# A change to a kernel

A Trainium2 kernel in raw Bass. Each change is traced through the code before it is run; then its result is given, and at the end why.

## The inputs

From the reference program:

~~~python
kernel_name = 'mk_seq_preln_d1_jaxref_r4_96f8ed'
_drawn_inputs = setup_inputs
def setup_inputs(seed: int=0):
    np.random.seed(seed)
    _w = jnp.asarray
    def _L0_attn_setup():
        import jax, jax.numpy as jnp
        import numpy as np
        B, T, D = (2, 512, 256)
        H = 16
        HD = D // H
        WINDOW = 128
        N_GLOBAL = 1
        SCALE = 1.0 / np.sqrt(HD)
        def _attend_mask(T):
            idx = jnp.arange(T)
            dist = jnp.abs(idx[:, None] - idx[None, :])
            attend = dist <= WINDOW
            glb = idx < N_GLOBAL
            attend = attend | glb[:, None] | glb[None, :]
            return attend
        key = jax.random.key(seed)
        ks = jax.random.split(key, 5)
        scale_w = 1.0 / np.sqrt(D)
        return {'x': jax.random.normal(ks[0], (B, T, D), dtype=jnp.float32), 'Wq': jax.random.normal(ks[1], (D, D), dtype=jnp.float32) * scale_w, 'Wk': jax.random.normal(ks[2], (D, D), dtype=jnp.float32) * scale_w, 'Wv': jax.random.normal(ks[3], (D, D), dtype=jnp.float32) * scale_w, 'Wo': jax.random.normal(ks[4], (D, D), dtype=jnp.float32) * scale_w}
    _L0_attn_in = _L0_attn_setup()
    def _L0_ffn_setup():
        import jax, jax.numpy as jnp
        import numpy as np
        def _bitlinear(x, w_latent):
            scale = jax.lax.stop_gradient(jnp.clip(jnp.mean(jnp.abs(w_latent), axis=1, keepdims=True), 1e-05, None))
            tern = jnp.clip(jnp.round(w_latent / scale), -1.0, 1.0)
            w = w_latent + jax.lax.stop_gradient(tern - w_latent)
            return x @ (w * scale).T
        key = jax.random.key(seed)
        ks = jax.random.split(key, 6)
        dim, hidden, rank = (256, 1024, 16)
        B, S = (4, 1024)
        x = jax.random.normal(ks[0], (B, S, dim), dtype=jnp.float32)
        w_fc = 0.02 * jax.random.normal(ks[1], (hidden, dim), dtype=jnp.float32)
        w_proj = 0.02 * jax.random.normal(ks[2], (dim, hidden), dtype=jnp.float32)
        u = 0.02 * jax.random.normal(ks[3], (hidden, rank), dtype=jnp.float32)
        v = 0.02 * jax.random.normal(ks[4], (rank, dim), dtype=jnp.float32)
        fast_b = jax.random.normal(ks[5], (rank, rank), dtype=jnp.float32)
        gate = jnp.float32(0.05)
        return {'x': x, 'fast_b': fast_b, 'w_fc': w_fc, 'w_proj': w_proj, 'u': u, 'v': v, 'gate': gate}
    _L0_ffn_in = _L0_ffn_setup()
    _d = {'L0_attn_x': _L0_attn_in['x'], 'L0_attn_Wq': _L0_attn_in['Wq'], 'L0_attn_Wk': _L0_attn_in['Wk'], 'L0_attn_Wv': _L0_attn_in['Wv'], 'L0_attn_Wo': _L0_attn_in['Wo'], 'L0_ffn_fast_b': _L0_ffn_in['fast_b'], 'L0_ffn_w_fc': _L0_ffn_in['w_fc'], 'L0_ffn_w_proj': _L0_ffn_in['w_proj'], 'L0_ffn_u': _L0_ffn_in['u'], 'L0_ffn_v': _L0_ffn_in['v'], 'L0_ffn_gate': _L0_ffn_in['gate']}
    _x0 = _d['L0_attn_x']
    _d['L0_attn_x'] = jax.random.normal(jax.random.fold_in(jax.random.key(seed), 1), (4, 2048, 256), dtype=_x0.dtype)
    del _x0
    return _d
def setup_inputs(seed=0):
    import zlib
    import numpy as np
    out = dict(_drawn_inputs(seed))
    spreads = {}
    factors = {'L0_ffn_fast_b': 8.0, 'L0_ffn_u': 8.0, 'L0_ffn_v': 8.0}
    for name, (base, spread) in spreads.items():
        noise = np.random.default_rng([zlib.crc32(name.encode()), seed]).standard_normal(out[name].shape)
        drawn = base * np.exp(spread * noise) if base else spread * noise
        out[name] = jnp.asarray(drawn.astype(out[name].dtype))
    for name, factor in factors.items():
        out[name] = (out[name] * factor).astype(out[name].dtype)
    return out
~~~

## The kernel

This version passes the check below. Parts that the changes do not touch are left out, as marked.

~~~python
from contextlib import ExitStack
import numpy as np
import concourse.bass as bass
from concourse import mybir
ACT = mybir.ActivationFunctionType
ALU = mybir.AluOpType
AX = mybir.AxisListType
F32 = mybir.dt.float32
F32R = mybir.dt.float32r
BF16 = mybir.dt.bfloat16
P = 128
B, T, D = 4, 2048, 256
H, HD = 16, 16
HID = 1024
RANK = 16
MH = HID // P
N = B * T
KT = D // P
GT = 512
TB = GT // P
G = N // GT
GB = T // GT
VW = HD + 1
# ... lines 24 to 26 left out
NEG = -3.0e38
TWO_ONES = float(np.array([0x3F803F80], np.uint32).view(np.float32)[0])
DMA = 16
HIGH, MID, LOW = 0, 1, 2
PLACE = ({HIGH: 0, MID: 1, LOW: 2}, {LOW: 0, MID: 1, HIGH: 2})
PARTS = 3
SLOTS = 6
SINGLES = ((MID, HIGH, HIGH), (HIGH, MID, HIGH))
SLOT_ROWS = SLOTS * HD
SHIFT_ROWS = 3
NQ = 4
UPG = H // NQ
UNITS = G * UPG
# ... lines 40 to 45 stand in the diff
WINDOW = 3 * KPITCH
class Group:
    def __init__(self, g):
        self.g, self.par, self.half = g, g % 2, g // 2
        self.ring, self.turn = g % 4, g // 4
        self.batch, self.of_batch = g // GB, g % GB
# ... lines 52 to 59 left out
def identity(pool, tile, sem):
    pool.memset(tile, 1.0).then_inc(sem, 1)
    pool.wait_ge(sem, 1)
    pool.affine_select(out=tile, in_=tile, compare_op=ALU.is_equal, fill=0.0, base=0,
                       pattern=[[-1, P]], channel_multiplier=1).then_inc(sem, 1)
class Norm:
    def __init__(self, nc, ctx, name, outer=None, powers=0):
        self.powers = powers
        def sb(n, shape):
            return ctx.enter_context(nc.sbuf_tensor(f"{name}_{n}", shape, F32))
        self.name = name
        self.stats = sb("stats", [P, TB, 6])
        self.mv = sb("meanvar", [P, 2, TB, 2])
        self.ve = sb("var_eps", [P, 2, TB])
        self.sd = sb("stddev", [P, 2, TB])
        self.r0 = sb("rstd_first", [P, TB])
        self.t0 = sb("newton", [P, TB])
        self.rs = sb("rstd", [P, 2, TB])
        self.exponent = sb("exponent", [P, TB])
        self.shift = sb("shift", [P, 2, TB])
        self.eps = sb("eps", [P, 1])
        self.s_step, self.s_sd, self.s_back, self.s_shift, self.s_scaled, self.s_power = (
            (outer or ctx).enter_context(nc.semaphore(f"{name}_{n}")) for n in ("step", "sd", "back", "shift", "scaled", "power"))
# ... lines 83 to 92 left out
    def spread(self, v, q):
        par, base = q.par, q.g * 3
        v.wait_ge(self.s_step, base + 1)
# ... lines 96 to 103 left out
    def rstd(self, v, q):
        par, base = q.par, q.g * 5
# ... lines 106 to 143 left out
    def factor_begin(self, v, q):
        base = q.g * 3
        v.wait_ge(self.s_sd, q.g + 1)
        v.reciprocal(self.r0[:], self.sd[:, q.par, :]).then_inc(self.s_back, 1)
        v.wait_ge(self.s_back, base + 1)
        v.scalar_tensor_tensor(out=self.t0[:], in0=self.mv[:, q.par, :, 1], scalar=EPS, in1=self.r0[:],
                               op0=ALU.add, op1=ALU.mult).then_inc(self.s_back, 1)
    def factor_end(self, v, q):
        base = q.g * 3
        v.wait_ge(self.s_back, base + 2)
        v.scalar_tensor_tensor(out=self.t0[:], in0=self.t0[:], scalar=-0.5, in1=self.r0[:],
                               op0=ALU.mult, op1=ALU.mult).then_inc(self.s_back, 1)
        v.wait_ge(self.s_back, base + 3)
# ... lines 157 to 181 left out
        ins = pe.matmul(out, lhs_lo[k], rhs_hi[k], start=False, stop=(k == n - 1))
    return ins
def block_mask(pool, tile, groups, size, base, sem, value=1.0):
# ... lines 185 to 187 left out
    pool.affine_select(out=tile, in_=tile, compare_op=ALU.is_ge, fill=0.0, base=base,
                       pattern=[[-size, groups]], channel_multiplier=1).then_inc(sem[0], 1)
    pool.wait_ge(sem[0], start + 2)
# ... lines 191 to 197 stand in the diff
            return ctx.enter_context(nc.sbuf_tensor(f"p_{name}", shape, dt))
        def sem(name):
            return ctx.enter_context(nc.semaphore(f"p_{name}"))
# ... lines 201 to 207 stand in the diff
        wv_hi = sb("wv_hi", [P, B, KT, D + H], F32R)
        wv_lo = sb("wv_lo", [P, B, KT, D + H], F32R)
# ... lines 210 to 214 left out
        x0_t = sb("x0_t", [P, KT, B])
        head_of = sb("head_of", [P, KT, H])
# ... lines 217 to 225 stand in the diff
        seq_of = sb("seq_of", [P, B])
        ones = sb("ones", [P, P])
        m_tok, m_neg, m_diag = sb("m_tok", [P, B * H]), sb("m_neg", [B * H, 1]), sb("m_diag", [B * H, B * H])
# ... lines 229 to 235 stand in the diff
        c_bank = x0_bank[:, P:2 * P]
        turn_bank, over_bank, sum_bank, total_bank = banks[0], banks[1], banks[2], banks[3]
        norm = Norm(nc, ctx, "n1")
        weights.begin(nc, ctx, ident, ones, (qk_bank[2], qk_bank[3], v_bank[0], v_bank[1]))
        s_w, s_id, s_ones = sem("weights_in"), sem("ident"), sem("ones")
# ... lines 241 to 245 left out
        s_qk, s_v = sem("qk"), sem("v")
        s_high, s_rest, s_mid, s_low, s_vout = (
            sem("high"), sem("rest"), sem("mid"), sem("low"), sem("v_out"))
# ... lines 249 to 255 stand in the diff
        v_of = va[:].rearrange("p (b n) e -> p b n e", b=B)
        s0_of = v_of[:, :, :, VROW:VROW + H]
        LN, LF, LT, LP = 1, 2, 3, 4
        def part_of(q, u, part):
            place = PLACE[u // KT][part]
# ... lines 261 to 267 left out
        def _(sp):
            sp.dma_start(x0[:], x[:, 0:1, :].rearrange("b a d -> (b a) d")).then_inc(s_x0, DMA)
            for w in range(3):
                sp.dma_start(w_in[:, w], attn_w[w].rearrange("(m p) k -> p m k", p=P)).then_inc(s_w, DMA)
            def body(at):
# ... lines 273 to 277 left out
                if q := at(LP):
# ... lines 279 to 284 left out
                    for m in range(KT):
                        rows = k_dram[bass.ds(q.g, 1), 2 * m:2 * m + 2].rearrange("a i d s h t -> (a i d) s h t")
                        sp.wait_ge(s_gap, q.g * KT + m + 1)
                        for place in range(PARTS):
                            sp.dma_start(rows[:, place], k_parts[:, q.par, m, place]).then_inc(s_kout[q.par], DMA)
                    sp.wait_ge(s_vout, q.g * TB + TB)
# ... lines 291 to 303 stand in the diff
            count = [s_mask, 0]
            for k in range(KT):
                block_mask(pool, head_of[:, k, :], H, HD, k * P, count, QSCALE)
            pool.memset(va[:, :, 0:VROW].rearrange("p n (h e) -> p n h e", e=VW)[:, :, :, HD:VW], 1.0
                        ).then_inc(s_ones, 1)
# ... lines 309 to 314 left out
            for b in range(B):
                pool.affine_select(out=own[:], in_=own[:], compare_op=ALU.not_equal, fill=1.0, base=-QR * b,
                                   pattern=[[-1, H], [0, VW]], channel_multiplier=1).then_inc(s_mask, 1)
# ... lines 318 to 324 left out
            def body(at):
                if q := at(LP):
                    for u in range(2 * KT):
# ... lines 328 to 335 left out
                        if q.of_batch == 0:
                            wait(pool, s_gap, (q.g - 1) * KT + m + 1)
                            pool.tensor_tensor(key0[:, m, :], keys[:, :, 0, 1], one[:], ALU.mult).then_inc(s_key0, 1)
                            pool.wait_ge(s_key0, q.batch * KT + m + 1)
                        pool.tensor_tensor(keys[:, :, :, 0], key0[:, m, :].unsqueeze(2).broadcast_to([P, PARTS, TB]),
# ... lines 341 to 346 stand in the diff
            for w in range(3):
                pe.wait_ge(s_w, 3 * DMA)
                for k in range(KT):
                    for m in range(KT):
                        ins = pe.transpose(w_bank[w][:, k * D + m * P:k * D + m * P + P],
                                           w_in[:, w, m, k * P:k * P + P], ident[:])
# ... lines 353 to 364 left out
            def wv(tile, q):
# ... lines 366 to 530 left out
        def _(dve):
# ... lines 532 to 648 left out
            dve.scalar_tensor_tensor(out=picked[:].rearrange("p h e -> p (h e)"), in0=sum_bank[:, 0:VROW],
                                     scalar=rden[:, 0:1], in1=own[:].rearrange("p h e -> p (h e)"),
                                     op0=ALU.mult, op1=ALU.mult).then_inc(s_rv, 2)
            dve.wait_ge(s_rpe, 4)
            dve.tensor_copy(row[:], total_bank[0:B, 0:VROW].rearrange("b (h e) -> b h e", h=H)[:, :, 0:HD]
                            ).then_inc(s_rv, 1)
class Unit:
    def __init__(self, n):
        self.n, self.i = n, n % UPB
        self.gi, self.hq, self.batch = self.i // UPG, n % UPG, n // UPB
        self.g, self.gpar = n // UPG, n // UPG % 2
        self.p0, self.q, self.upar, self.uhalf = n % P0_BUFS, n % Q_BUFS, n % 2, n // 2
        self.ghalf = self.g // 2
# ... lines 662 to 667 left out
HEAD_COLS = 3 * GT
CUT_AHEAD, CUT_BEHIND, CUT_STEP = 0, 2, 3
# ... lines 670 to 672 left out
TILES = NQ * TB
# ... lines 674 to 679 left out
L_MAX, L_SHIFT, L_SCORE, L_SUM, L_OUT = 2, 3, 4, 5, 6
# ... lines 681 to 687 left out
class Weights:
    def __init__(self, nc, outer, wo, fast_b, w_fc, w_proj, u, v, gate):
        def sem(name):
            return outer.enter_context(nc.semaphore(f"w_{name}"))
        with ExitStack() as place:
            def sb(name, shape, dt=F32R):
                return place.enter_context(nc.sbuf_tensor(f"w_{name}", shape, dt))
            self.w1_t, self.w2_t = sb("w1_t", [P, KT, HID]), sb("w2_t", [P, MH, D])
            self.wo_hi, self.wo_lo = sb("wo_hi", [P, KT, D]), sb("wo_lo", [P, KT, D])
            self.u_t, self.v_t = sb("u_t", [P, HID]), sb("v_t", [P, KT, 2, P])
            self.mag_row, self.mag = sb("mag_row", [P, 2 * D], F32), sb("mag", [P, MH], F32)
        self.words = 4 * KT * HID // 2 + 2 * KT * D + HID + 2 * KT * P + 2 * D + MH
        self.wo, self.fast_b, self.w_fc, self.w_proj, self.u, self.v, self.gate = wo, fast_b, w_fc, w_proj, u, v, gate
        self.s_in, self.s_w1in, self.s_w2in = sem("in"), sem("w1_in"), sem("w2_in")
        self.s_dve, self.s_low, self.s_tern1, self.s_tern2 = sem("vector"), sem("below"), sem("tern1"), sem("tern2")
        self.s_pt, self.s_pc, self.s_lo = sem("turned"), sem("copied"), sem("low")
# ... lines 704 to 721 stand in the diff
    SMALL = 5
    def load(self, sp, g):
        with self.nc.allow_non_contiguous_dma(reason="16 by 16, turned"):
            if g == 2:
                sp.dma_start(self.w1_in[:], self.w_fc.rearrange("(m p) k -> p m k", p=P)).then_inc(self.s_w1in, DMA)
            if g == 4:
                sp.dma_start(self.u_in[:], self.u.rearrange("(m p) r -> p m r", p=P)).then_inc(self.s_in, DMA)
                sp.dma_start(self.v_in[:], self.v).then_inc(self.s_in, DMA)
                sp.dma_start(self.gate_c[:], self.gate.rearrange("(a b) -> a b", a=1).to_broadcast((P, 1))
                             ).then_inc(self.s_in, DMA)
                sp.dma_start(self.wo_in[:], self.wo.rearrange("(m p) k -> p m k", p=P)).then_inc(self.s_in, DMA)
                sp.dma_start(self.fb_t[:], self.fast_b.rearrange("a b -> b a")).then_inc(self.s_in, DMA)
            if g == 7:
                sp.dma_start(self.w2_in[:], self.w_proj.rearrange("(m p) k -> p m k", p=P)).then_inc(self.s_w2in, DMA)
# ... lines 736 to 738 left out
    def dve_part(self, dve, i):
# ... lines 740 to 744 left out
        elif i == self.U:
# ... lines 746 to 750 left out
            dve.tensor_copy(self.u_hi[:], self.u_div[:]).then_inc(self.s_u, 1)
# ... lines 752 to 828 left out
    def pe_w1(self, pe, n):
        k, c = divmod(n, 2)
        pe.wait_ge(self.s_tern1, MH)
# ... lines 832 to 865 left out
    def act_w1(self, act, n):
        k, c = n // 2, n % 2 * GT
        act.wait_ge(self.s_pt, 3 + n)
        act.activation(self.w1_t[:, k, c:c + GT], self.ring[(2 + n) % 4][:], ACT.Copy).then_inc(self.s_pc, 1)
    def act_u(self, act, n):
        act.wait_ge(self.s_pt, 7 + n)
        act.activation(self.u_t[:, n * GT:(n + 1) * GT], self.ring[2 + n][:], ACT.Copy).then_inc(self.s_pc, 1)
# ... lines 873 to 875 left out
                       ).then_inc(self.s_pc, 1)
    def act_mag(self, act):
# ... lines 878 to 893 stand in the diff
            self.x_rows = over("x", [P, 4, TB, D])
            over("fill1", [P, fill])
            self.xt_hi, self.xt_lo = over("xt_hi", [P, 2, KT, GT], F32R), over("xt_lo", [P, 2, KT, GT], F32R)
# ... lines 897 to 909 stand in the diff
        self.sums = sb("sums", [P, 2, GT])
        self.turned = sb("turned", [P, 2, TB, NQ, VW])
        self.p0 = sb("p0", [P, P0_BUFS, NQ, TB])
        self.t0 = sb("key0_part", [P, 3, TB, NQ, HD])
# ... lines 914 to 919 stand in the diff
        self.sum_bank, self.turn = self.banks[4], self.banks[5:8]
        self.s_score, self.s_exp, self.s_sum, self.s_sumout, self.s_s_read, self.s_tile_read = (
# ... lines 922 to 927 stand in the diff
            ins = pe.transpose(self.turn[TURN_OF_S % TURN_BANKS][:, t * P:t * P + P],
                               self.sums[:, u.upar, t * P:t * P + P], self.ident[:])
        ins.then_inc(self.s_s, 1)
    def act_sums_read(self, act, u):
# ... lines 932 to 934 left out
        act.activation(self.turned[:, u.upar],
                       self.turn[TURN_OF_S % TURN_BANKS][:].rearrange("p (t h e) -> p t h e", t=TB, h=NQ)
                       [:, :, :, 0:VW], ACT.Copy).then_inc(self.s_s_read, 1)
# ... lines 938 to 940 left out
def stage_attend(nc, outer, block, q_dram, k_dram, va_dram, o_dram, sh, feed):
    with ExitStack() as ctx:
        def sb(name, shape, dt=F32):
            return ctx.enter_context(nc.sbuf_tensor(f"a_{name}", shape, dt))
        def sem(name):
            return outer.enter_context(nc.semaphore(f"a_{name}"))
        kt, qw, ident, sums, turned, p0, t0, den, rden, num, ob = (
# ... lines 948 to 954 stand in the diff
        d0 = sb("d0", [P, 2, TILES])
        rest = sb("neg_rest", [TILES, P])
# ... lines 957 to 965 stand in the diff
        s_tile_read, s_s_read, s_score, s_exp, s_sum, s_sumout, s_out = (
            sh.s_tile_read, sh.s_s_read, sh.s_score, sh.s_exp, sh.s_sum, sh.s_sumout, sh.s_out)
        s_s, s_den, s_rden, s_num = sh.s_s, sh.s_den, sh.s_rden, sh.s_num
        s_high, s_rest, s_mid, s_low = sem("m_high"), sem("m_rest"), sem("m_mid"), sem("m_low")
        s_d0, s_p0 = sem("d0"), sem("p0")
# ... lines 971 to 980 stand in the diff
            start = (gi * TB + t - 1) * KPITCH
            return start, max(0, -start), min(WINDOW, KROW - start)
        def window(gi):
            return (1 if gi == 0 else 0), (TB + 1 if gi == GB - 1 else TB + 2)
# ... lines 985 to 1002 stand in the diff
                    for part, ready in ((HIGH, s_high), (MID, s_mid), (LOW, s_low)):
                        sp.wait_ge(ready, u.n + 1)
                        row = qw[u.q][SLOT_ROWS + part:SLOT_ROWS + part + 1, :, :]
                        sp.dma_start(row.rearrange("s h (t q) -> s (h t) q", q=P),
                                     shift[:, u.upar, part, :]).then_inc(s_row[u.upar], DMA)
                if (u := at(L_SHIFT)) and u.hq == 0:
                    wait(sp, s_sum, u.n - UPG)
                    lo, hi = window(u.gi)
                    sp.dma_start(vw[:, u.gpar, lo:hi, :],
                                 va_dram[bass.ds(u.g * GT + (lo - 1) * P, (hi - lo) * P), :]
                                 .rearrange("(w p) n -> p w n", p=P)).then_inc(s_v[u.gpar], DMA)
                if (u := at(L_SHIFT)) and u.gi == 0:
                    wait(sp, s_t0, u.n - UPG + 1)
                    cols = slice(u.hq * NQ * VW, (u.hq + 1) * NQ * VW)
# ... lines 1017 to 1022 stand in the diff
                if (u := at(L_OUT)) and u.hq == UPG - 1 and u.n < UNITS - 1:
                    sp.wait_ge(s_o, u.n + 1)
                    dst = o_dram[bass.ds(u.g * GT, GT), :].rearrange("(t p) d -> p t d", p=P)
                    if u.gi == 0:
                        sp.dma_start(dst[1:P, 0], ob[1:P, u.gpar, 0]).then_inc(s_out[u.gpar], DMA)
                        sp.dma_start(dst[:, 1:TB], ob[:, u.gpar, 1:TB]).then_inc(s_out[u.gpar], DMA)
                    else:
                        sp.dma_start(dst, ob[:, u.gpar]).then_inc(s_out[u.gpar], DMA)
# ... lines 1031 to 1055 stand in the diff
                    pool.wait_ge(s_exp, u.n * CHUNKS + (half + 1) * CHUNKS // 2)
                first, sign = ((CUT_AHEAD, 1), (CUT_BEHIND, -1))[side]
                blocks = pe_w[:, u.upar].rearrange("p (a c q) -> p a c q", a=2, q=P)[:, half, first::CUT_STEP, :]
                pool.affine_select(out=blocks, in_=blocks, compare_op=ALU.is_ge, fill=0.0, base=0,
                                   pattern=[[0, NQ // 2 * HEAD_COLS // P // CUT_STEP], [sign, P]],
                                   channel_multiplier=-sign).then_inc(s_cut, 1)
            def body(at):
                um, us, uo = at(L_SHIFT), at(L_SCORE), at(L_OUT)
                if um:
                    pool.wait_ge(s_mid, um.n + 1)
                    pool.tensor_tensor(shift[:, um.upar, LOW, :], rest[:], shift[:, um.upar, MID, :], ALU.subtract
                                       ).then_inc(s_low, 1)
                    pool.wait_ge(s_tile_read, um.n * TILES + TILES)
                    wait(pool, s_p0, um.n - 1)
# ... lines 1070 to 1077 left out
                if us:
                    pool.wait_ge(s_p0, us.n + 1)
                    if us.gi == 0:
                        pool.tensor_tensor(p0[:, us.p0], p0[:, us.p0], gate0[:], ALU.mult).then_inc(s_gate, 1)
                        pool.wait_ge(s_gate, us.batch * UPG + us.hq + 1)
                        pool.wait_ge(s_v0[us.hq], (us.batch + 1) * DMA)
                    wait(pool, s_num, us.n - 2)
# ... lines 1085 to 1104 left out
                if us:
                    cut(us, 0, 1)
                    cut(us, 1, 0)
                    cut(us, 1, 1)
# ... lines 1109 to 1116 stand in the diff
                    before = k - TURN_BANKS
                    if before == TURN_OF_M and um:
                        pe.wait_ge(s_rest, um.n + 1)
                    elif before == TURN_OF_S and uo:
                        pe.wait_ge(s_s_read, uo.n + 1)
                    elif before < 0:
                        if ux:
                            wait(pe, s_tile_read, (ux.n - 1) * TILES + TILE_OF_TURN[before + TURNS] + 1)
                    elif ux:
                        tile = TILE_OF_TURN.get(before, TILE_OF_TURN.get(before - TURN_BANKS, -1))
                        wait(pe, s_tile_read, ux.n * TILES + tile + 1)
                    else:
                        pe.wait_ge(s_tile_read, UNITS * TILES)
                def maxima_turned():
# ... lines 1131 to 1136 stand in the diff
                    if uo:
                        bank_read(TURN_OF_S)
                        sh.pe_sums_turned(pe, uo)
                def max_tile(j):
# ... lines 1141 to 1147 stand in the diff
                    pe.matmul(turn[TURN_OF_TILE[j] % TURN_BANKS][:, lo:hi],
                              qw[ux.q][0:SLOT_ROWS, h, t * P:t * P + P],
                              kt[ux.hq][0:SLOT_ROWS, h, start + lo:start + hi], start=True, stop=True
                              ).then_inc(s_tile, 1)
                def score_bank(n):
                    if not us:
# ... lines 1154 to 1159 stand in the diff
                    if n % 2 == 0:
                        wait(pe, s_exp, us.n * CHUNKS + c - 1)
                    h, third = n // 3, n % 3
                    tiles = [x for x in SCORE_TILES if x[0] == third and in_group(us.gi, x[2])]
# ... lines 1164 to 1171 left out
                def sum_block(o):
# ... lines 1173 to 1175 left out
                    if o == 0:
                        pe.wait_ge(s_cut, up.n * 4 + 4)
                        wait(pe, s_sumout, up.n)
                        if up.hq == 0:
                            pe.wait_ge(s_v[up.gpar], (up.ghalf + 1) * DMA)
# ... lines 1181 to 1213 left out
        def _(act):
            def body(at):
                us, um, uo = at(L_SCORE), at(L_SHIFT), at(L_OUT)
                if uo:
                    act.wait_ge(s_sum, uo.n + 1)
                    wait(act, s_s, uo.n - 1)
                    act.activation(sums[:, uo.upar, :], sum_bank[:], ACT.Copy).then_inc(s_sumout, 1)
                if um:
                    act.wait_ge(s_m, um.n + 1)
                    wait(act, s_row[um.upar], um.uhalf * DMA * SHIFT_ROWS)
# ... lines 1224 to 1227 left out
                for c in range(CHUNKS):
                    if us:
                        act.wait_ge(s_score, us.n * CHUNKS + c + 1)
                        if c == 0:
                            wait(act, s_sum, us.n - 1)
# ... lines 1233 to 1236 left out
                    if um and c == 1:
                        act.wait_ge(s_rest, um.n + 1)
                        act.activation(shift[:, um.upar, MID, :], rest[:], ACT.Copy).then_inc(s_mid, 1)
                    if um and c == 4:
                        act.wait_ge(s_d0, um.n + 1)
                        wait(act, s_den, um.n + 1 - P0_BUFS)
                        act.activation(p0[:, um.p0].rearrange("p h t -> p (h t)"), d0[:, um.upar, :], ACT.Exp
                                       ).then_inc(s_p0, 1)
                if uo and uo.n == UNITS - 2:
                    feed.act_norm_high(act, Group(0))
# ... lines 1247 to 1259 stand in the diff
                    if um and j == 2:
                        dve.wait_ge(s_high, um.n + 1)
                        wait(dve, s_low, um.n)
                        dve.scalar_tensor_tensor(out=rest[:], in0=turn[TURN_OF_M % TURN_BANKS][0:TILES, 0:P], scalar=-1.0,
                                                 in1=shift[:, um.upar, HIGH, :], op0=ALU.mult, op1=ALU.subtract
                                                 ).then_inc(s_rest, 1)
                    if ux:
# ... lines 1267 to 1269 left out
                        if j == 0:
                            wait(dve, s_d0, ux.n - 1)
                        dve.wait_ge(s_tile, ux.n * TILES + j + 1)
                        dve.tensor_tensor_reduce(
                            out=masked[:, ux.upar, h, t:t + hi - lo], in0=bank[:, lo:hi],
                            in1=band[:, lo:hi], scale=1.0, scalar=NEG, op0=ALU.add, op1=ALU.max,
                            accum_out=mx[:, ux.hq, c:c + 1]).then_inc(s_tile_read, 1)
                    if um and um.n == UNITS - 1 and j == 4:
                        feed.dve_o_high(dve, Group(0))
                        feed.dve_o_low(dve, Group(0))
                    if uo and uo.n == UNITS - 3 and j == 4:
                        feed.dve_x1(dve, Group(0))
# ... lines 1282 to 1287 stand in the diff
                    feed.dve_scale(dve, Group(0), range(TB))
                    feed.dve_norm_low(dve, Group(0))
# ... lines 1290 to 1292 left out
class Feed:
    def __init__(self, nc, ctx, x, o_dram, sh, weights, out):
        def sem(name):
            return ctx.enter_context(nc.semaphore(f"f_{name}"))
        self.sh, self.w = sh, weights
        self.scaled = ctx.enter_context(nc.sbuf_tensor("f_scaled", [P, 2, 2 * D], F32))
        self.norm = Norm(nc, ctx, "n2", powers=1)
        banks = sh.banks
        self.t_bank, self.a_bank, self.h_bank, self.y_bank = banks[5:7], banks[0:2], banks[2:4], (banks[4], banks[7])
        self.o_dram = o_dram
        self.x_v = x.rearrange("b (g t p) d -> (b g) p t d", t=TB, p=P)
        self.out_v = out.rearrange("b (g t p) d -> (b g) p t d", t=TB, p=P)
        self.s_oin, self.s_xin = [sem("o_in0"), sem("o_in1")], [sem(f"x_in{i}") for i in range(4)]
        self.s_ot, self.s_oth, self.s_otc, self.s_a, self.s_x1 = (
            sem("o_turned"), sem("o_high"), sem("o_low"), sem("attn"), sem("x1"))
        self.s_xt, self.s_hi, self.s_lo = sem("xn_turned"), sem("xt_hi"), sem("xt_lo")
        self.s_h, self.s_r, self.s_sq, self.s_r2hi, self.s_r2lo = (
            sem("hidden"), sem("relu"), sem("square"), sem("square_hi"), sem("square_lo"))
        self.s_z, self.s_zhi, self.s_zlo = sem("z"), sem("z_high"), sem("z_low")
        self.s_y, self.s_yc, self.s_fin = sem("y"), sem("y_scaled"), sem("final")
        self.s_out = [sem(f"out{i}") for i in range(4)]
# ... lines 1314 to 1318 left out
        sh = self.sh
# ... lines 1320 to 1337 left out
        sh = self.sh
# ... lines 1339 to 1369 left out
    def pe_attention(self, pe, q):
        w, sh = self.w, self.sh
# ... lines 1372 to 1374 left out
        for c in range(2):
            wait(pe, self.s_x1, (q.g - 1) * 2 + c + 1)
            for t in range(2):
                part = slice((2 * c + t) * P, (2 * c + t + 1) * P)
# ... lines 1379 to 1383 left out
        w, sh = self.w, self.sh
# ... lines 1385 to 1400 left out
    def pe_output(self, pe, q, j):
        sh = self.sh
# ... lines 1403 to 1406 left out
        for c in range(2):
            if j == 0:
                wait(pe, self.s_yc, (q.g - 1) * 2 + c + 1)
            for t in range(2):
                part, y = slice((2 * c + t) * P, (2 * c + t + 1) * P), self.y_bank[c][:, t * D:t * D + D]
# ... lines 1412 to 1431 left out
        sh = self.sh
# ... lines 1433 to 1440 left out
        sh = self.sh
# ... lines 1442 to 1470 left out
    def dve_z_low(self, dve, q):
        part = slice(2 * 32, 2 * 32 + RANK)
# ... lines 1473 to 1476 left out
        sh = self.sh
# ... lines 1478 to 1491 left out
    sh, norm = feed.sh, feed.norm
# ... lines 1493 to 1594 left out
def layer(nc, x, wq, wk, wv, wo, fast_b, w_fc, w_proj, u, v, gate, out):
    q_dram = nc.dram_tensor("q_parts", [G, UPG, HD, PARTS, NQ, GT], BF16, kind="Internal").ap()
    k_dram = nc.dram_tensor("k_parts", [G, UPG, HD, PARTS, NQ, KGT], BF16, kind="Internal").ap()
# ... lines 1598 to 1607 stand in the diff
        stage_feed(block, feed)
_INS = ["x", "Wq", "Wk", "Wv", "Wo", "fast_b", "w_fc", "w_proj", "u", "v", "gate"]
def kernel(**inputs):
# ... lines 1611 to 1625 left out
~~~

## The check

Each version is built for the chip and then run in the instruction-level simulator with its race detector on. The run must end, and the outputs must be finite and agree with the reference within bounds. A version can fail by a data race, a semaphore race, a deadlock, NaN or inf, wrong values, a read of memory that it has not written, or a refusal by the build. The simulator fills memory that was never written with NaN and refuses most reads of bytes that still belong to an earlier tile.

## Change 1, to the kernel above

~~~diff
--- before.py
+++ after.py
@@ -40,6 +40,7 @@
 UPB = GB * UPG
 P0_BUFS = 2 * UPG
 Q_BUFS = 6
+PRELOADED = 2
 KPITCH = P + 1
 KGT = TB * KPITCH
 KROW = T // P * KPITCH
@@ -191,7 +192,7 @@
     pool.affine_select(out=tile, in_=tile, compare_op=ALU.is_ge, fill=0.0, base=size - 1 - base,
                        pattern=[[size, groups]], channel_multiplier=-1).then_inc(sem[0], 1)
     sem[1] = start + 3
-def stage_project(nc, x, attn_w, q_dram, k_dram, va_dram, o_dram, weights):
+def stage_project(nc, x, attn_w, q_dram, k_dram, va_dram, o_dram, weights, sh):
     NB, QR, VS = T // P, 32, VROW + VW
     with ExitStack() as ctx:
         def sb(name, shape, dt=F32):
@@ -201,7 +202,6 @@
         xb = sb("x", [P, 4, TB, D])
         xn = sb("xn", [P, 2, TB, D])
         xt_hi = sb("xt_hi", [P, 2, KT, GT], F32R)
-        ident = sb("ident", [P, P])
         w_in = sb("w_in", [P, 3, KT, D])
         wt_hi = sb("wt_hi", [P, 2, KT, D], F32R)
         wt_lo = sb("wt_lo", [P, 2, KT, D], F32R)
@@ -217,9 +217,11 @@
         q0 = sb("q0", [P, KT, B])
         q0_d = sb("q0_diag", [P, KT, B, H])
         xt_lo = sb("xt_lo", [P, 2, KT, GT], F32R)
+        rest = sb("rest", [P, 2 * KT, GT])
+        weights.begin_early(nc, ctx)
+        ident = sb("ident", [P, P])
         q_parts = sb("q_parts", [P, 2, KT, PARTS, GT], BF16)
         k_parts = sb("k_parts", [P, 2, KT, PARTS, KGT], BF16)
-        rest = sb("rest", [P, 2 * KT, GT])
         key0, one = sb("key0", [P, KT, PARTS], BF16), sb("one", [P, PARTS], BF16)
         va = sb("va", [P, N // P, VS])
         own = sb("own", [P, H, VW])
@@ -229,7 +231,7 @@
         w0 = sb("w0", [P, B, NB, H])
         rden = sb("rden", [P, 1])
         picked = sb("picked", [P, H, VW])
-        row = sb("row", [B, H, HD])
+        row, s_row = sh.row, sh.s_row0
         banks = [ctx.enter_context(nc.psum_tensor(f"p_bank{i}", [P, GT], F32)) for i in range(8)]
         t_bank, qk_bank, v_bank = banks[0:2], banks[2:6], banks[6:8]
         w_bank, x0_bank = (banks[2], banks[4], banks[6]), banks[7]
@@ -249,7 +251,7 @@
         s_gap, s_key0, s_one = sem("gap"), sem("key0"), sem("one")
         s_qout, s_kout, s_vstored = [sem("q_out0"), sem("q_out1")], [sem("k_out0"), sem("k_out1")], sem("v_stored")
         s_mask = sem("mask")
-        s_rv, s_rpe, s_rexp, s_row = sem("row_vector"), sem("row_tensor"), sem("row_exp"), sem("row_out")
+        s_rv, s_rpe, s_rexp = sem("row_vector"), sem("row_tensor"), sem("row_exp")
         STORES = PARTS * KT
         MASKS = 3 * KT + 3 + 1 + B
         x_v = x.rearrange("b (g t p) d -> (b g) p t d", t=TB, p=P)
@@ -291,13 +293,15 @@
                     sp.dma_start(va_dram[bass.ds(q.g * GT, GT), :].rearrange("(t p) n -> p t n", p=P),
                                  va[:, bass.ds(q.g * TB, TB), 0:VROW]).then_inc(s_vstored, DMA)
             sweep(body, LP)
+            sp.wait_ge(s_v, G * TB)
+            for n in range(PRELOADED):
+                sh.load_unit(sp, Unit(n), q_dram, k_dram)
             for par in range(2):
                 sp.wait_ge(s_qout[par], DMA * STORES * (G // 2))
                 sp.wait_ge(s_kout[par], DMA * STORES * (G // 2))
             sp.wait_ge(s_vstored, DMA * G)
             sp.wait_ge(s_rv, 8)
             sp.dma_start(o_dram[0:N:T, :], row[:].rearrange("b h e -> b (h e)")).then_inc(s_row, DMA)
-            sp.wait_ge(s_row, DMA)
         @block.gpsimd
         def _(pool):
             identity(pool, ident[:], s_id)
@@ -341,6 +345,15 @@
                                            one[:].unsqueeze(2).broadcast_to([P, PARTS, TB]), ALU.mult
                                            ).then_inc(s_gap, 1)
             sweep(body, LP)
+            sh.pool_band(pool)
+            pool.wait_ge(sh.s_band, 2)
+            pool.wait_ge(s_v, G * TB)
+            sh.pool_zeros(pool)
+            for q in range(PRELOADED):
+                sh.pool_ones(pool, q)
+            pool.wait_ge(sh.s_zero, Q_BUFS)
+            for q in range(PRELOADED):
+                pool.wait_ge(sh.s_ones[q], 1)
         @block.tensor
         def _(pe):
             pe.wait_ge(s_id, 2)
@@ -704,18 +717,21 @@
         self.s_u, self.s_mag, self.s_fill = sem("u"), sem("mag"), sem("fill")
     def keep(self, nc, ctx):
         ctx.enter_context(nc.sbuf_tensor("w_place", [P, self.words], F32))
+    def begin_early(self, nc, ctx):
+        self.u_in = ctx.enter_context(nc.sbuf_tensor("z_u_in", [P, MH, RANK], F32))
+        self.u_div = ctx.enter_context(nc.sbuf_tensor("z_u_div", [P, MH, RANK], F32))
+        self.u_hi = ctx.enter_context(nc.sbuf_tensor("z_u_hi", [P, MH, RANK], F32R))
     def begin(self, nc, ctx, ident, ones, ring):
         def sb(name, shape, dt=F32):
             return ctx.enter_context(nc.sbuf_tensor(f"z_{name}", shape, dt))
         self.nc, self.ident, self.ones, self.ring = nc, ident, ones, ring
         self.w1_in, self.w2_in, self.wo_in = sb("w1_in", [P, MH, D]), sb("w2_in", [P, KT, HID]), sb("wo_in", [P, KT, D])
-        self.u_in, self.v_in, self.fb_t = sb("u_in", [P, MH, RANK]), sb("v_in", [RANK, D]), sb("fb_t", [RANK, RANK])
+        self.v_in, self.fb_t = sb("v_in", [RANK, D]), sb("fb_t", [RANK, RANK])
         self.gate_c = sb("gate", [P, 1])
         self.below = sb("below", [P, D])
         self.mag1, self.half1, self.nhalf1 = sb("mag1", [P, MH]), sb("half1", [P, MH]), sb("nhalf1", [P, MH])
         self.mag2, self.half2, self.nhalf2 = sb("mag2", [P, KT]), sb("half2", [P, KT]), sb("nhalf2", [P, KT])
         self.inv1 = sb("inv1", [P, MH])
-        self.u_div, self.u_hi = sb("u_div", [P, MH, RANK]), sb("u_hi", [P, MH, RANK], F32R)
         self.u_rows = sb("u_rows", [P, MH, 4, P // 4])
         self.mag_diag = sb("mag_diag", [P, KT, P])
         self.v_low = sb("v_low", [P, KT, RANK])
@@ -878,16 +894,20 @@
         act.wait_ge(self.s_pt, 13)
         act.activation(self.mag_row[:], self.ring[0][:], ACT.Copy).then_inc(self.s_pc, 1)
 class Shared:
-    def __init__(self, nc, ctx):
+    def __init__(self, nc, outer, ctx, row, band):
         def sb(name, shape, dt=F32):
             return ctx.enter_context(nc.sbuf_tensor(f"e_{name}", shape, dt))
         def sem(name):
-            return ctx.enter_context(nc.semaphore(f"e_{name}"))
-        self.nc = nc
+            return outer.enter_context(nc.semaphore(f"e_{name}"))
+        self.nc, self.row, self.band = nc, row, band
         with ExitStack() as place:
             def over(name, shape, dt=F32):
                 return place.enter_context(nc.sbuf_tensor(f"f_{name}", shape, dt))
             fill = NQ * KROW // 2 - 4 * TB * D
+            self.xn = over("xn", [P, TB, D])
+            self.zs = over("z", [P, GT], F32R)
+            over("fill4", [P, NQ * GT // 2 - GT])
+            self.r2_hi, self.r2_lo = over("square_hi", [P, 4, GT], F32R), over("square_lo", [P, 4, GT], F32R)
             self.o_rows = over("o", [P, 2, TB, D])
             self.ot_hi, self.ot_lo = over("o_t_hi", [P, KT, GT], F32R), over("o_t_lo", [P, KT, GT], F32R)
             over("fill0", [P, fill])
@@ -897,13 +917,9 @@
             over("fill2", [P, fill])
             self.r, self.r2 = over("relu", [P, 4, GT]), over("square", [P, 4, GT])
             over("fill3", [P, fill])
-            self.xn = over("xn", [P, TB, D])
-            self.zs = over("z", [P, GT], F32R)
-            over("fill4", [P, NQ * GT // 2 - GT])
-            self.r2_hi, self.r2_lo = over("square_hi", [P, 4, GT], F32R), over("square_lo", [P, 4, GT], F32R)
+        q_all = sb("q", [P, Q_BUFS, NQ * GT // 2])
         k_all = sb("k", [P, UPG, NQ * KROW // 2])
         self.kt = [k_all[:, q].bitcast(BF16).rearrange("p (h t) -> p h t", h=NQ) for q in range(UPG)]
-        q_all = sb("q", [P, Q_BUFS, NQ * GT // 2])
         self.qw = [q_all[:, i].bitcast(BF16).rearrange("p (h t) -> p h t", h=NQ) for i in range(Q_BUFS)]
         assert (UNITS - 4) % Q_BUFS == 0 and Q_BUFS * NQ * GT // 2 == TB * D + NQ * GT // 2 + 8 * GT
         self.ident = sb("ident", [P, P])
@@ -914,6 +930,8 @@
         self.den, self.rden = sb("den", [P, 2, TB, NQ]), sb("rden", [P, 2, TB, NQ])
         self.num = sb("num", [P, 2, TB, NQ, HD])
         self.ob = sb("o", [P, 2, TB, D])
+        self.words = (Q_BUFS * NQ * GT // 2 + UPG * NQ * KROW // 2 + P + 2 * GT + 2 * TB * NQ * VW + P0_BUFS * NQ * TB
+                      + 3 * TB * NQ * HD + 4 * TB * NQ + 2 * TB * NQ * HD + 2 * TB * D)
         psum = ctx.enter_context(nc.psum_tensor("e_psum", [P, 8, GT], F32))
         self.banks = [psum[:, i, :] for i in range(8)]
         self.score = [psum[:, 2 * i:2 * i + 2, :].rearrange("p a n -> p (a n)") for i in range(2)]
@@ -922,6 +940,38 @@
             sem("score"), sem("exp"), sem("sum"), sem("sum_out"), sem("s_read"), sem("tile_read"))
         self.s_s, self.s_den, self.s_rden, self.s_num = sem("s"), sem("den"), sem("rden"), sem("num")
         self.s_o, self.s_out = sem("o"), [sem("out0"), sem("out1")]
+        self.s_load, self.s_row0 = [sem(f"qk_in{i}") for i in range(Q_BUFS)], sem("row0_out")
+        self.s_band, self.s_zero, self.s_ones = sem("band"), sem("zero"), [sem(f"ones{q}") for q in range(UPG)]
+    def keep(self, nc, ctx):
+        ctx.enter_context(nc.sbuf_tensor("e_place", [P, self.words], F32))
+    LOADS = 1 + len(SINGLES[0])
+    CHUNKS_OF = ((0, 1), (2,), (3,), ())
+    def load_unit(self, sp, u, q_dram, k_dram):
+        landed = self.s_load[u.q]
+        places = [(1, k_dram[u.batch * GB + c:u.batch * GB + c + 1, u.hq], self.kt[u.hq][:, :, c * KGT:(c + 1) * KGT])
+                  for c in self.CHUNKS_OF[u.gi]]
+        places += [(0, q_dram[u.g:u.g + 1, u.hq], self.qw[u.q])]
+        for which, src, dst in places:
+            src = src.rearrange("a d s h t -> (a d) s h t")
+            sp.dma_start(dst[0:PARTS * HD], src.rearrange("d s h t -> (d s) h t")).then_inc(landed, DMA)
+            for n, part in enumerate(SINGLES[which]):
+                sp.dma_start(dst[(PARTS + n) * HD:(PARTS + n + 1) * HD], src[:, PLACE[which][part]]
+                             ).then_inc(landed, DMA)
+    def loaded(self, u):
+        return sum(self.LOADS * (1 + len(self.CHUNKS_OF[Unit(n).gi])) for n in range(u.q, u.n + 1, Q_BUFS)) * DMA
+    def pool_band(self, pool):
+        band = self.band
+        pool.memset(band[:], 0.0).then_inc(self.s_band, 1)
+        pool.wait_ge(self.s_band, 1)
+        for cols, sign in ((slice(1, KPITCH), 1), (slice(2 * KPITCH + 1, WINDOW), -1)):
+            ins = pool.affine_select(out=band[:, cols], in_=band[:, cols], compare_op=ALU.is_ge, fill=NEG,
+                                     base=0, pattern=[[sign, P]], channel_multiplier=-sign)
+        ins.then_inc(self.s_band, 1)
+    def pool_zeros(self, pool):
+        for i in range(Q_BUFS):
+            pool.memset(self.qw[i][SLOT_ROWS:P].bitcast(F32), 0.0).then_inc(self.s_zero, 1)
+    def pool_ones(self, pool, q):
+        pool.memset(self.kt[q][SLOT_ROWS:P].bitcast(F32), TWO_ONES).then_inc(self.s_ones[q], 1)
     def pe_sums_turned(self, pe, u):
         pe.wait_ge(self.s_sumout, u.n + 1)
         for t in range(TB):
@@ -948,7 +998,7 @@
             sh.kt, sh.qw, sh.ident, sh.sums, sh.turned, sh.p0, sh.t0, sh.den, sh.rden, sh.num, sh.ob)
         vw = sb("v", [P, 2, TB + 2, VROW])
         v0 = sb("v0", [P, VROW])
-        band = sb("band", [P, WINDOW], BF16)
+        band = sh.band
         gate0 = sb("gate0", [P, NQ, TB])
         masked = sb("masked", [P, 2, NQ, MASKED])
         mx = sb("max", [P, UPG, TILES])
@@ -957,9 +1007,8 @@
         shift = sb("shift", [TILES, 2, SHIFT_ROWS, P], BF16)
         pe_w = sb("weights", [P, 2, NQ * HEAD_COLS])
         score, sum_bank, turn = sh.score, sh.sum_bank, sh.turn
-        s_init, s_pool, s_zero = sem("init"), sem("pool_init"), sem("zero")
-        s_ones = [sem(f"ones{q}") for q in range(UPG)]
-        s_load = [sem(f"qk_in{i}") for i in range(Q_BUFS)]
+        s_init, s_ident, s_gate0 = sem("init"), sem("ident"), sem("gate0")
+        s_zero, s_ones, s_load = sh.s_zero, sh.s_ones, sh.s_load
         s_v, s_v0 = [sem("v_in0"), sem("v_in1")], [sem(f"v0_in{q}") for q in range(UPG)]
         s_row = [sem("row0"), sem("row1")]
         s_tile, s_m = sem("tile"), sem("m")
@@ -971,10 +1020,6 @@
         s_cut = sem("cut")
         s_t0, s_gate = sem("t0"), sem("gate")
         s_o = sh.s_o
-        LOADS = 1 + len(SINGLES[0])
-        CHUNKS_OF = ((0, 1), (2,), (3,), ())
-        def loaded(u):
-            return sum(LOADS * (1 + len(CHUNKS_OF[Unit(n).gi])) for n in range(u.q, u.n + 1, Q_BUFS)) * DMA
         def stored(u):
             return (u.batch * (3, 2)[u.gpar] + (0, 0, 2, 1)[u.gi]) * DMA
         def keys_of(gi, t):
@@ -985,18 +1030,9 @@
         @block.sync
         def _(sp):
             def body(at):
-                if u := at(0):
+                if (u := at(0)) and u.n >= PRELOADED:
                     wait(sp, s_score, (u.n - Q_BUFS) * CHUNKS + CHUNKS)
-                    landed = s_load[u.q]
-                    places = [(1, k_dram[u.batch * GB + c:u.batch * GB + c + 1, u.hq], kt[u.hq][:, :, c * KGT:(c + 1) * KGT])
-                              for c in CHUNKS_OF[u.gi]]
-                    places += [(0, q_dram[u.g:u.g + 1, u.hq], qw[u.q])]
-                    for which, src, dst in places:
-                        src = src.rearrange("a d s h t -> (a d) s h t")
-                        sp.dma_start(dst[0:PARTS * HD], src.rearrange("d s h t -> (d s) h t")).then_inc(landed, DMA)
-                        for n, part in enumerate(SINGLES[which]):
-                            sp.dma_start(dst[(PARTS + n) * HD:(PARTS + n + 1) * HD], src[:, PLACE[which][part]]
-                                         ).then_inc(landed, DMA)
+                    sh.load_unit(sp, u, q_dram, k_dram)
                 if u := at(L_SHIFT):
                     if u.n < Q_BUFS:
                         sp.wait_ge(s_zero, u.n + 1)
@@ -1017,6 +1053,7 @@
                     sp.dma_start(v0[:, cols], va_dram[bass.ds(u.batch * T, 1), cols].to_broadcast((P, NQ * VW))
                                  ).then_inc(s_v0[u.hq], DMA)
                 if (u := at(L_SHIFT)) and u.n == UNITS - 2:
+                    sp.wait_ge(sh.s_row0, DMA)
                     feed.load_o(sp, Group(0))
                 if (u := at(L_SHIFT)) and u.n == UNITS - 1:
                     feed.load_x(sp, Group(0))
@@ -1031,25 +1068,15 @@
             march(body, L_OUT)
         @block.gpsimd
         def _(pool):
-            identity(pool, ident[:], s_pool)
-            pool.memset(band[:], 0.0).then_inc(s_pool, 1)
-            pool.wait_ge(s_pool, 3)
-            for cols, sign in ((slice(1, KPITCH), 1), (slice(2 * KPITCH + 1, WINDOW), -1)):
-                ins = pool.affine_select(out=band[:, cols], in_=band[:, cols], compare_op=ALU.is_ge, fill=NEG,
-                                         base=0, pattern=[[sign, P]], channel_multiplier=-sign)
-            ins.then_inc(s_pool, 1)
-            pool.wait_ge(s_pool, 4)
-            pool.memset(gate0[:], 1.0).then_inc(s_pool, 1)
-            pool.wait_ge(s_pool, 5)
+            identity(pool, ident[:], s_ident)
+            pool.memset(gate0[:], 1.0).then_inc(s_gate0, 1)
+            pool.wait_ge(s_gate0, 1)
             pool.affine_select(out=gate0[:], in_=gate0[:], compare_op=ALU.is_gt, fill=0.0, base=-P,
-                               pattern=[[0, NQ], [P, TB]], channel_multiplier=1).then_inc(s_pool, 1)
-            pool.wait_ge(s_pool, 6)
-            for i in range(Q_BUFS):
-                pool.memset(qw[i][SLOT_ROWS:P].bitcast(F32), 0.0).then_inc(s_zero, 1)
-            for q in range(UPG // 2, UPG):
-                pool.memset(kt[q][SLOT_ROWS:P].bitcast(F32), TWO_ONES).then_inc(s_ones[q], 1)
-            pool.wait_ge(s_zero, Q_BUFS)
-            for q in range(UPG // 2, UPG):
+                               pattern=[[0, NQ], [P, TB]], channel_multiplier=1).then_inc(s_gate0, 1)
+            pool.wait_ge(s_gate0, 2)
+            for q in range(PRELOADED, UPG):
+                sh.pool_ones(pool, q)
+            for q in range(UPG):
                 pool.wait_ge(s_ones[q], 1)
             def cut(u, half, side):
                 if side == 0:
@@ -1109,8 +1136,6 @@
             march(body, L_OUT)
         @block.tensor
         def _(pe):
-            pe.wait_ge(s_init, 3)
-            pe.wait_ge(s_pool, 2)
             def body(at):
                 um, ux, us, up, uo = at(L_SHIFT), at(L_MAX), at(L_SCORE), at(L_SUM), at(L_OUT)
                 def bank_read(k):
@@ -1131,6 +1156,8 @@
                     if um:
                         pe.wait_ge(s_tile_read, um.n * TILES + TILES)
                         bank_read(TURN_OF_M)
+                        if um.n == 0:
+                            pe.wait_ge(s_ident, 2)
                         pe.transpose(turn[TURN_OF_M % TURN_BANKS][0:TILES, 0:P], mx[:, um.hq, :], ident[:]
                                      ).then_inc(s_m, 1)
                 def sums_turned():
@@ -1141,7 +1168,7 @@
                     if not ux:
                         return
                     if j == 0:
-                        pe.wait_ge(s_load[ux.q], loaded(ux))
+                        pe.wait_ge(s_load[ux.q], sh.loaded(ux))
                     bank_read(TURN_OF_TILE[j])
                     t, h = divmod(j, NQ)
                     start, lo, hi = keys_of(ux.gi, t)
@@ -1154,6 +1181,8 @@
                         return
                     c = n // 2
                     if n == 0:
+                        if us.n == 0:
+                            pe.wait_ge(s_init, 3)
                         if us.n < UPG:
                             pe.wait_ge(s_ones[us.hq], 1)
                         pe.wait_ge(s_row[us.upar], (us.uhalf + 1) * DMA * SHIFT_ROWS)
@@ -1247,13 +1276,7 @@
             march(body, L_OUT)
         @block.vector
         def _(dve):
-            dve.memset(score[0][:], 0.0).then_inc(s_init, 1)
-            dve.memset(score[1][:], 0.0).then_inc(s_init, 1)
-            dve.memset(sum_bank[:], 0.0).then_inc(s_init, 1)
-            dve.wait_ge(s_pool, 4)
-            for q in range(UPG // 2):
-                dve.memset(kt[q][SLOT_ROWS:P].bitcast(F32), TWO_ONES).then_inc(s_ones[q], 1)
-            dve.wait_ge(s_pool, 6)
+            dve.wait_ge(sh.s_band, 2)
             def body(at):
                 ux, um, uo = at(L_MAX), at(L_SHIFT), at(L_OUT)
                 for j in range(TILES):
@@ -1282,6 +1305,10 @@
                         feed.dve_front(dve, Group(0))
                     if uo and j == 10:
                         sh.dve_denominators(dve, uo)
+                if ux and ux.n == 0:
+                    dve.memset(score[0][:], 0.0).then_inc(s_init, 1)
+                    dve.memset(score[1][:], 0.0).then_inc(s_init, 1)
+                    dve.memset(sum_bank[:], 0.0).then_inc(s_init, 1)
                 if uo and uo.n == UNITS - 3:
                     feed.norm.rstd_power(dve, Group(0))
                     feed.dve_o_low(dve, Group(1))
@@ -1598,10 +1625,15 @@
     va_dram = nc.dram_tensor("v_ones", [N, VROW], F32, kind="Internal").ap()
     o_dram = nc.dram_tensor("attention", [N, D], F32, kind="Internal").ap()
     with ExitStack() as outer:
-        weights = Weights(nc, outer, wo, fast_b, w_fc, w_proj, u, v, gate)
-        stage_project(nc, x, (wq, wk, wv), q_dram, k_dram, va_dram, o_dram, weights)
+        row = outer.enter_context(nc.sbuf_tensor("row", [B, H, HD], F32))
+        band = outer.enter_context(nc.sbuf_tensor("band", [P, -(-WINDOW // 16) * 16], BF16))
+        with ExitStack() as place:
+            weights = Weights(nc, outer, wo, fast_b, w_fc, w_proj, u, v, gate)
+            place.enter_context(nc.sbuf_tensor("place", [P, weights.words], F32))
+            sh = Shared(nc, outer, place, row, band)
+        stage_project(nc, x, (wq, wk, wv), q_dram, k_dram, va_dram, o_dram, weights, sh)
         weights.keep(nc, outer)
-        sh = Shared(nc, outer)
+        sh.keep(nc, outer)
         feed = Feed(nc, outer, x, o_dram, sh, weights, out)
         block = outer.enter_context(nc.Block())
         stage_attend(nc, outer, block, q_dram, k_dram, va_dram, o_dram, sh, feed)
~~~

### Trace

1. The hunks, in order.
 - `PRELOADED = 2`.
 - `stage_project` gains `sh`. Project tile order changes: `ident` and `rest` move, and `begin_early` places `u_in`, `u_div`, `u_hi`. `row` and its semaphore come from `sh`.
 - SP issues `load_unit` for units 0 and 1 before the store waits; the final `s_row` wait goes.
 - Pool builds `band`, zeros in 6 q buffers and ones in k buffers 0 and 1 after the sweep.
 - `Shared` gets outer semaphores, q before k, `words` and `keep`, and takes in the load helpers.
 - `stage_attend` skips loads below unit 2, waits `s_row0` before `load_o`, splits `s_pool` into `s_ident` and `s_gate0`, and moves the `s_init` memsets and waits.
 - `layer` places `row`, `band`, then `sh` above `weights.words` in a closed scope.

2. Is `sh.words` right? q is 6*4*512/2 = 6144 words. k is 4*4*2064/2 = 16512. ident is 128, sums 1024, turned 2*4*4*17 = 544, p0 8*16 = 128, t0 768, den and rden 64, num 512, ob 2048. The expression has the same ten terms, with `4 * TB * NQ` = 64. The weights sum is 4096+1024+1024+512+512+8 = 7176. `e_place` after `w_place` therefore covers exactly the bytes where `sh` was laid, starting at word 7176 past `band`. Closed.

3. Does the feed overlay still match? In the q area: xn 1024, z 512, fill4 512, square_hi and square_lo 4096, total 6144, which is the assertion's value. Each k slot is 4*2064/2 = 4128 words, and `fill` is 4128-4096 = 32, so o, x, relu and the rest still start on k slots. Both halves of the layout moved together. Closed.

4. Which project tiles lie under the preloaded bytes? Counted in words after `band`: xb 0-4096, xn to 6144, xt_hi to 8192, w_in to 9728, wt_hi to 10752, wt_lo to 11776, wv_hi to 13952, wv_lo to 16128. Lines 210 to 214 are left out; call their size L. Then x0_t 8, head_of 32, q0 8, q0_d 128, xt_lo 2048, rest 2048 and the three u tiles 384 reach 20784+L, where `ident` starts. The q buffers take 7176-13320, k0 takes 13320-17448 and k1 17448-21576.

5. Is `ident`, or `q_parts` behind it, overwritten by k1? `pool_ones(pool, 1)` writes partitions 96 to 127 up to word 21576. `ident` is safe if L is at least 792 words. Those five declarations are unseen; `x0`, which receives B rows of D, is not printed as a tile and would be 256 words if it stands there. The bound cannot be closed from print. `ident` and both parts tiles now stand behind `rest` and the u tiles, which is the order this overlay needs. This stays an open risk, not a finding.

6. Are the covered tiles dead? Both SP and Pool wait `s_v` at G*TB = 64, after the last V matmuls. Those read xt_hi, xt_lo, wv_hi and wv_lo. The skill's TensorE page says matmuls start and complete in program order, so a matmul that stood before them is done too. `w_in` feeds set-up transposes, and `wt` feeds Q and K products. For `rest`, SP has the waits of its last body before storing the parts, lines 279 to 284 being left out. The Pool body at LP runs the four units of group 15 before the sweep ends.

7. Could the u tiles still be needed, since weight transposes use `ring` banks after projection? `act_u` evacuates turned columns of width 1024. `u_rows` is [P, 8, 4, 32], which is 8 blocks of 128 columns, the fitting source. It remains in `begin`, behind `ident`, as do `w1_in`, `w2_in` and `wo_in`. `u_in` arrives at g == 4 and `dve_part` converts it at step U into `u_div` and `u_hi`; the remaining reads are left out. The final row work uses `ident`, `ones`, `own`, `va` and masks, all from `ident` on.

8. Do the early loads read finished DRAM data? Units 0 and 1 are batch 0, g 0, hq 0 and 1. They read k_dram groups 0 and 1 and q_dram group 0. The full `s_qout` and `s_kout` waits now come afterwards, and the Trainium skill says DMAs on one queue are not ordered. The parts tiles have two slots, so groups 2 and 3 must wait for the group 0 and 1 stores before rewriting them, and SP waits on those rewrites before storing later groups. By group 15 the early stores are long observed through that chain; the writers' waits are in left-out lines. Groups 14 and 15 are not loaded.

9. Do load and memset collide? `load_unit` writes partitions 0-47 and then 48-95, three single parts of 16. Memsets write 96-127. They are disjoint. In attend, row DMAs into partitions 96-98 wait `s_zero`, and Pool had waited for 6 in project.

10. Semaphore counts. `LOADS` is 4. Units 0 and 1 each issue 4*(1+2) = 12 DMAs, 192 counts on `s_load[0]` and `s_load[1]`. `loaded(Unit(0))` gives 4*3*16 = 192. Unit 6 is gi 1: 192+4*2*16 = 320 on `s_load[0]`, and its load waits for unit 0's scores. All increments of one slot are needed at each wait, so the per-DMA ambiguity the DMA page warns of does not arise. The semaphores are outer, like the weights' ones, and are not reused.

11. The removed row wait. `row` is outer and never rewritten. The DMA writes o_dram rows 0, 2048 and so on; gi 0 stores use `dst[1:P, 0]`, so nothing overlaps. `load_o` waits `s_row0` at 16 before reading. Closed.

12. Removed starting waits. Turning maxima is the first use of the new `ident`, and `s_ident` 2 guards it; sums turn two steps later. `max_tile` uses turn banks 5 to 7 only. The score memsets come after DVE's tile loop at ux 0, step 2; PE asks `s_init` 3 at step 4. DVE needs only tiles PE issues in step 2, so no cycle forms. Banks 0 to 4 have no earlier attend user.

13. `band` is written whole by memset, then selected after `s_band` 1, and DVE waits for 2. Its 400 columns cover WINDOW 387. `gate0` is guarded by `s_gate0` 1 and 2. `s_ones`: Pool adds slots 2 and 3, and waits for all four. Memsets and selects on SBUF are legal for Pool.

14. Space: `band` adds 800 bytes to project and `row` 1024 bytes to attend. The totals need left-out lines. The PSUM handle in `Shared` covers all 8 banks, and no printed tile takes PSUM in the attend stage or the feed.

15. Weighing: no fault is certain. The riskiest new access is the k1 fill and load at words 17448-21576 under project's tail; `pool.wait_ge(s_v, G * TB)` and the new tile order close it, given 792 words in the unseen declarations. Failing that, wrong values or a race on `ident` would follow. The forecast is a pass.

Verdict before the run: it passes the check (chance of passing: 73 in 100).

### Result

The version passed the check.

## Why change 1 passed

A near version failed with a data race:

~~~text
RaceCondition: Serialization hazard (Pool instruction with Q7 core 6 writing SBUF partitions 96-111 then Pool instruction with Q7 core 0 writing SBUF partitions 96-111): the earlier instruction is Pool instruction #133 and engine Pool is only synchronized with Pool instructions through #131 when the current instruction issues; two Q7 cores both reading, or both writing, the same 16 SBUF partitions at the same time can corrupt data and hang the Pool engine (seen on trn2 hardware). Make the Pool engine wait for the earlier instruction's completion before it issues the current one.
Earlier instruction:
[cut]
~~~

From that version to this one:

~~~diff
--- before.py
+++ after.py
@@ -347,8 +347,12 @@
             sweep(body, LP)
             sh.pool_band(pool)
+            pool.wait_ge(sh.s_band, 2)
             pool.wait_ge(s_v, G * TB)
             sh.pool_zeros(pool)
             for q in range(PRELOADED):
                 sh.pool_ones(pool, q)
+            pool.wait_ge(sh.s_zero, Q_BUFS)
+            for q in range(PRELOADED):
+                pool.wait_ge(sh.s_ones[q], 1)
         @block.tensor
         def _(pe):
~~~

The easiest place to break was the new run of Pool instructions after the project sweep. `pool_band` works on all partitions from start 0, so Q7 core 6 writes partitions 96-111. `pool_zeros` then writes `self.qw[i][SLOT_ROWS:P]`, start 96, and cores are counted from an operand's start, so core 0 writes 96-111. Different bytes do not help: the message's rule is that two Q7 cores must not write the same 16 partitions at once.

`pool.wait_ge(sh.s_band, 2)` makes Pool wait for the final `affine_select` before the first zero memset. The near version lacks it, and `pool.wait_ge(s_v, G * TB)` says nothing about Pool's own work in `pool_band`. Its message has core 6 then core 0 on 96-111, with Pool synchronized only through #131 and the earlier instruction #133. Likely #131 is the band memset, waited by `self.s_band, 1`, and #133 the second select; the cut message does not name them.

The other added waits, `s_zero` at `Q_BUFS` and `s_ones[q]` at 1, complete the start-96 memsets before the attend stage's `identity` works from start 0, the reverse change of cores. Omitting only those was not run.

On a chip. No chip run of this version is shown, and a pass in the simulator leaves that open.

The trace in hindsight. The forecast was right, but the trace closed the Pool work without the hazard that decides it. Step 13 stopped at "DVE waits for 2" and never tested Pool's own `s_band` wait; step 9 compared only DMA and memset partitions; step 15 ranked the k1 overlay riskiest. Step 12 is false in "sums turn two steps later": `L_SHIFT` is 3 and `L_OUT` is 6, so three steps; its conclusion stands. The other sums recount correctly, 7176, 20784, 21576 and 792 among them. Steps 4 to 8 and 14 rested partly on left-out lines. The pass settles, for the checker, the doubts over `ident` under k1, `rest`, the u tiles, store order and space.

To carry over. When Pool instructions with different start partitions are put next to each other, count the Q7 cores from each operand's start, and check that Pool waits for the earlier one's completion wherever two cores meet, both reading or both writing, on the same 16 partitions, even if the bytes differ.
